# A change to a kernel

A Trainium2 kernel in raw Bass. Each change is traced through the code before it is run; then its result is given, and at the end why.

## The inputs

From the reference program:

~~~python
kernel_name = 'mk_cond_seq_d4_seqx_r8_cfd7d5'
~~~

The reference program's inputs, by name, type and shape:

~~~text
x: float32 [16, 128, 128]
condB_dt: float32 [16]
itok_B_34_63: int32 [16]
fside_Bx16xSxS_0: float32 [16, 16, 128, 128]
condB_gatescore: float32 [16]
condB_safetyscore: float32 [16]
mask_Bx1xSxS_bk0: bool [16, 1, 128, 128]
L0_cond_A_grid: float32 [2, 128, 128]
L0_cond_B_grid: float32 [3, 128, 128]
L1_cond_W_ada: float32 [128, 256]
L1_cond_b_ada: float32 [256]
L1_cond_Wq: float32 [128, 128]
L1_cond_bq: float32 [128]
L1_cond_Wk: float32 [128, 128]
L1_cond_bk: float32 [128]
L1_cond_Wv: float32 [128, 128]
L1_cond_bv: float32 [128]
L1_cond_Wo: float32 [128, 128]
L1_cond_bo: float32 [128]
L1_cond_W1: float32 [128, 512]
L1_cond_b1: float32 [512]
L1_cond_W2: float32 [512, 128]
L1_cond_b2: float32 [128]
L1_cond_g2: float32 [128]
L1_cond_beta2: float32 [128]
L2_cond_Wq: float32 [128, 128]
L2_cond_bq: float32 [128]
L2_cond_Wk: float32 [128, 128]
L2_cond_bk: float32 [128]
L2_cond_Wv: float32 [128, 128]
L2_cond_bv: float32 [128]
L2_cond_Wo: float32 [128, 128]
L2_cond_bo: float32 [128]
L2_cond_W1: float32 [128, 512]
L2_cond_b1: float32 [512]
L2_cond_W2: float32 [512, 128]
L2_cond_b2: float32 [128]
L2_cond_gamma1: float32 [128]
L2_cond_beta1: float32 [128]
L2_cond_gamma2: float32 [128]
L2_cond_beta2: float32 [128]
L3_cond_U: float32 [128, 32]
L3_cond_V: float32 [128, 32]
L3_cond_safety_bias: float32 [128]
L3_cond_gate_w1: float32 [32, 128]
L3_cond_gate_b1: float32 [32]
L3_cond_gate_w2: float32 [1, 32]
L3_cond_gate_b2: float32 [1]
L3_cond_resp_w: float32 [128, 32]
L3_cond_resp_b: float32 [128]
~~~

## The kernel

This version passes the check below. Parts that the changes do not touch are left out, as marked.

~~~python
from contextlib import ExitStack
import numpy as np
import concourse.bass as bass
from concourse import mybir
F32 = mybir.dt.float32
BF16 = mybir.dt.bfloat16
I32 = mybir.dt.int32
U32 = mybir.dt.uint32
U8 = mybir.dt.uint8
ALU = mybir.AluOpType
ACT = mybir.ActivationFunctionType
AX = mybir.AxisListType
ds = bass.ds
B, S, D, H, DH, FF = 16, 128, 128, 16, 8, 512
GB = 4
NG = B // GB
GW = GB * D
PR = H // 2
HU = H // 2
UW = HU * S
# ... lines 21 to 24 left out
HROWS = SLOTS * DH
TOK = B * S
LN_EPS = 1e-5
GS_EPS = 1e-8
NEG = -1e30
ISQ = float(DH) ** -0.5
MAGIC = 0x5F3759DF
C_ID, C_PD1, C_ND1, C_HD2, C_CAUS, C_FREQ, C_PHASE, C_QUART, C_GSM = 0, 128, 256, 384, 512, 640, 641, 642, 643
C_ALL = C_GSM + 2 * R
V_BADA, V_G2, V_BETA2, V_B1, V_GA1, V_BE1, V_GA2, V_BE2, V_B1B = 0, 2, 3, 4, 8, 9, 10, 11, 12
V_ALL = 16
def constants():
    c = np.zeros((128, C_ALL), np.float32)
    n = S
# ... lines 39 to 51 left out
    c[:, C_CAUS:C_CAUS + 128] = np.where(np.tril(np.ones((n, n), bool)), 0.0, NEG)
# ... lines 53 to 59 left out
def build(nc, a, out):
    ctx = ExitStack()
    with ctx:
# ... lines 63 to 66 left out
        X = sb("X", [128, B, D])
# ... lines 68 to 70 left out
        KS = sb("KS", [128, PR, 2, TOK], BF16)
        FS = sb("FS", [128, 4, HU, S])
        VP = sb("VP", [128, 2, H, 32])
        MSK = sb("MSK", [128, B, S], BF16)
        CST = sb("CST", [128, C_ALL])
        IDB = sb("IDB", [128, 128], BF16)
        CAUS = sb("CAUS", [128, 128], BF16)
# ... lines 78 to 102 left out
        NI = sb("NI", [128, B], I32)
        NY = sb("NY", [128, B])
        MX = sb("MX", [128, 4, HU])
        RSUM = sb("RSUM", [128, H])
# ... lines 107 to 113 left out
        P = ctx.enter_context(nc.psum_tensor("P", [128, 8, 512], F32))
        QKD = nc.dram_tensor("qk_parts", (2, 2, 3, 128, TOK), BF16, kind="Internal").ap()
        ident = CST[:, C_ID:C_ID + 128]
        pD1T = CST[:, C_PD1:C_PD1 + 128]
        nD1T = CST[:, C_ND1:C_ND1 + 128]
        hD2T = CST[:, C_HD2:C_HD2 + 128]
# ... lines 120 to 137 left out
        TI = early(128, B).bitcast(I32)
# ... lines 139 to 141 left out
        MU8 = early(1040, B * S // 4).bitcast(U8).rearrange("q (b k) -> q b k", b=B)
# ... lines 143 to 146 left out
        gws = sb("gws", [128, 16])
# ... lines 148 to 160 left out
        xn = work(0, 2, GB, D)
# ... lines 162 to 165 left out
        SE = work(0, 4, HU, S)
        pT = work(4096, 2, HU, S)
        cs = work(6144, 2, 2 * S)
# ... lines 169 to 174 left out
        ld_const, ld_vec, ld_w, ld_gs, ld_mask, ld_row = (sem(f"ld_{n}") for n in ("const", "vec", "w", "gs", "mask", "row"))
        f_landed = [sem(f"f_landed{g}") for g in range(NG)]
        fs_landed = [sem(f"fs_landed{k}") for k in range(5)]
        gs_dot, gs_norm, gs_step, gs_chain = sem("gs_dot"), sem("gs_norm"), sem("gs_step"), sem("gs_chain")
        su_pe, su_dve, su_act = sem("setup_pe"), sem("setup_dve"), sem("setup_act")
        zeros_set, mask_set, vrp_turned = sem("zeros_set"), sem("mask_set"), sem("biases_turned")
        s_prod, s_fT, s_fTp, s_H, s_U, s_df, s_stage, s_x0 = (sem(n) for n in (
            "stencil_products", "f_transposed", "fT_products", "H_ready", "U_ready", "df_ready", "stage_ready", "x_ready"))
        stats_st, stats_done, newton = sem("stats_st"), sem("stats_done"), sem("newton")
        p_norm, p_T, p_xT, p_back, p_nat, p_q, p_qf, p_r, p_q2, p_q3, p_v = (sem(n) for n in (
            "normed", "transposed", "xT_ready", "x_back", "x_natural", "qkv_ready", "qk_evacuated", "qk_rest", "qk_second",
# ... lines 186 to 188 left out
        rm_pe, rm_dve, su_chain, gs_mask, gs_inv, gs_pool = sem("resp_matrix_pe"), sem("resp_matrix_dve"), sem("setup_chain"), sem("gs_masked"), sem("gs_inverse"), sem("gs_pool")
        gs_log, ada_in, grt_ready = sem("gs_log"), sem("ada_weights_used"), sem("grt_ready")
        a_qk, a_add, a_max, a_sub, a_exp, a_T, a_pT, a_pv, a_cs, a_ct, a_rs, a_ctx, a_vp = (sem(n) for n in (
            "scores_ready", "biased", "max_ready", "shifted", "exp_done", "probs_transposed", "probsT_ready", "pv_done",
            "ctxT_copied", "ctx_back", "rowsum_inv", "ctx_ready", "v_padded"))
        o_cp, o_T, o_cT, o_wo, o_res, o_bo = (sem(n) for n in (
            "ctx_staged", "ctx_T", "ctxT_ready", "wo_done", "x1_ready", "x1_bias"))
        m_n, m_T, m_hT, m_f, m_g, m_y, m_t, m_u, m_d, m_x = (sem(n) for n in (
            "ff_normed", "ff_T", "ff_hT", "ff_up", "ff_gelu", "ff_down", "ff_biased", "ff_sum", "ff_diff", "ff_x"))
        r_cp, r_T, r_hT, r_pl, r_m, r_g1, r_h1, r_g2, r_ba, r_st, r_t, r_o, r_out = (sem(n) for n in (
            "l3_staged", "l3_T", "l3_hT", "l3_pooled", "l3_resp", "l3_gate1", "l3_h1", "l3_gate2", "l3_base", "l3_strength",
            "l3_biased", "l3_out", "out_written"))
        GS = R // 2
        N_CONST = 5 * 16
        N_VEC = 16 * 16
# ... lines 204 to 210 stand in the diff
            sp.dma_start(CST[:, :], a["consts"]).then_inc(ld_const, 16)
            sp.dma_start(GRID[:, 0:2, :], a["L0_cond_A_grid"].rearrange("c x y -> x c y")).then_inc(ld_const, 16)
            sp.dma_start(GRID[:, 2:5, :], a["L0_cond_B_grid"].rearrange("c x y -> x c y")).then_inc(ld_const, 16)
            sp.dma_start(DTB[:, :], a["condB_dt"][None, :].to_broadcast([128, B])).then_inc(ld_const, 16)
            sp.dma_start(TI, a["itok_B_34_63"][None, :].to_broadcast([128, B])).then_inc(ld_const, 16)
# ... lines 216 to 221 stand in the diff
            for name, at, n in vecs:
                sp.dma_start(VR[at:at + n, :], a[name].rearrange("(n d) -> n d", n=n)).then_inc(ld_vec, 16)
            sp.dma_start(GB1[:, :], a["L3_cond_gate_b1"][:, None], allow_slow_non_contiguous=True).then_inc(ld_vec, 16)
            for i, name in enumerate(("L1_cond_bq", "L1_cond_bk", "L2_cond_bq", "L2_cond_bk")):
                sp.dma_start(VRP[i:i + 1, :], a[name][None, :]).then_inc(ld_vec, 16)
            sp.dma_start(WADA, a["L1_cond_W_ada"]).then_inc(ld_vec, 16)
            sp.dma_start(LW[0:R, :], a["L3_cond_gate_w1"]).then_inc(ld_vec, 16)
            for l in range(2):
                n = f"L{l + 1}_cond_"
                sp.dma_start(WQ0[:, l, 0, :], a[n + "Wq"]).then_inc(ld_w, 16)
# ... lines 232 to 234 left out
                sp.dma_start(W1[:, l, :], a[n + "W1"]).then_inc(ld_w, 16)
                sp.dma_start(W2[:, l, :, :], a[n + "W2"].rearrange("(c f) d -> f c d", c=NF)).then_inc(ld_w, 16)
            sp.dma_start(W2G[:, :], a["L3_cond_gate_w2"].rearrange("a b -> b a"), allow_slow_non_contiguous=True).then_inc(ld_w, 16)
            sp.dma_start(GB2[:, :], a["L3_cond_gate_b2"][None, :].to_broadcast([128, 1])).then_inc(ld_w, 16)
            for l in range(2):
                n = f"L{l + 1}_cond_"
                sp.dma_start(BVB[:, l, :], a[n + "bv"][None, :].to_broadcast([128, D])).then_inc(ld_row, 16)
                sp.dma_start(BOB[:, l, :], a[n + "bo"][None, :].to_broadcast([128, D])).then_inc(ld_row, 16)
                sp.dma_start(B2B[:, l, :], a[n + "b2"][None, :].to_broadcast([128, D])).then_inc(ld_row, 16)
            sp.dma_start(CB[:, 0, :], a["L3_cond_resp_b"][None, :].to_broadcast([128, D])).then_inc(ld_row, 16)
# ... lines 245 to 251 stand in the diff
                    sp.dma_start(dst, a["fside_Bx16xSxS_0"][u // 2, HU * (u % 2):HU * (u % 2) + HU, rows, :].rearrange("h q k -> q h k"))\
                      .then_inc(fs_landed[min(u, 4)], 16)
            sp.dma_start(gsb[:, 0, 0, :], a["L3_cond_U"]).then_inc(ld_gs, 16)
            sp.dma_start(gsb[:, 0, 1, :], a["L3_cond_V"]).then_inc(ld_gs, 16)
            sp.dma_start(LR[:, :], a["L3_cond_resp_w"]).then_inc(ld_gs, 16)
            def stacks(l):
                def parts(g):
                    sp.wait_ge(p_q3, 2 * (NG * l + g + 1))
                    for m in range(2):
                        sp.dma_start(QKD[l, m, :, :, g * GW:(g + 1) * GW].rearrange("s r t -> r s t"), qp[:, g % 2, m, :, :])\
                          .then_inc(parts_out[g % 2], 16)
                def gather(g, some=range(6)):
# ... lines 264 to 270 stand in the diff
                    if (l or g) and 0 in some:
                        sp.wait_ge(stacks_in, N_STACK * (NG * l + g))
                    for k in some:
                        h2, part = k // 3, k % 3
                        s0, n = ((0, 3), (3, 3), (6, 2))[part]
                        rows = slice(64 * h2 + DH * s0, 64 * h2 + DH * (s0 + n))
                        sp.dma_start(QS[rows, :, cols],
                                     QKD[l, 0, part:part + 1, 64 * h2:64 * h2 + 64, cols].rearrange("s (d r) t -> s d r t", r=PR)
                                     .to_broadcast([n, DH, PR, GW])).then_inc(stacks_in, 16)
                        sp.dma_start(KS[rows, :, h2, cols],
                                     QKD[l, 1, 0:n, 64 * h2:64 * h2 + 64, cols].rearrange("s (d r) t -> s d r t", r=PR)).then_inc(stacks_in, 16)
# ... lines 282 to 309 left out
            sp.wait_ge(r_out, 16 * NG)
        @block.gpsimd
        def _(pool):
            def products():
                for g in range(NG):
                    par = g % 2
                    f4 = fS[:, g, :].rearrange("p (b y) -> p b y", b=GB)
                    pool.wait_ge(f_landed[g], 16)
                    if g >= 2:
                        pool.wait_ge(s_df, g - 1)
# ... lines 320 to 325 stand in the diff
                src = V[:, ds(b, 1), :].rearrange("k o (r e) -> k (o r) e", r=PR)
                for h2 in range(2):
                    pool.tensor_copy(vp5[:, PR * par:PR * par + PR, h2, h2, 0:DH], src[:, :, DH * h2:DH * h2 + DH]).then_inc(a_vp, 1)
            def pad_first(l, b):
                src = V[:, b, :].rearrange("k (r e) -> k r e", r=PR)
                for h2 in range(2):
                    pool.tensor_copy(vp5[:, PR * b:PR * b + PR, h2, h2, 0:DH], src[:, :, DH * h2:DH * h2 + DH]).then_inc(a_vp, 1)
            def shift(u, c):
# ... lines 334 to 356 stand in the diff
            def gs_turn(k, par):
                s, d = gsb[:, par, :, :], gsb[:, 1 - par, :, :]
                pool.wait_ge(gs_mask, k + 1)
                pool.tensor_tensor(gpr[:, :, :], gcm[:, :, 1:R], s[:, :, 0:1].to_broadcast([128, 2, R - 1]), ALU.mult).then_inc(gs_pool, 1)
                pool.wait_ge(gs_inv, 2 * k + 1)
                pool.tensor_tensor(d[:, :, R - 1], s[:, :, 0], gws[:, 6:8], ALU.mult).then_inc(gs_pool, 1)
                pool.wait_ge(gs_inv, 2 * k + 2)
                pool.wait_ge(gs_pool, 3 * k + 1)
                pool.tensor_tensor(gpr[:, :, :], gpr[:, :, :], gws[:, 8:10, None].to_broadcast([128, 2, R - 1]), ALU.mult).then_inc(gs_pool, 1)
                pool.wait_ge(gs_pool, 3 * k + 3)
# ... lines 367 to 397 left out
        def _(pe):
            mm, tr = nc.tensor.matmul, nc.tensor.transpose
            pe.wait_ge(ld_const, N_CONST)
# ... lines 401 to 443 left out
            def project(l):
                pe.wait_ge(ld_w, N_W)
                def turn(g):
                    n, par = NG * l + g + 1, g % 2
                    pe.wait_ge(p_norm, n)
                    if g >= 2:
                        pe.wait_ge(p_xT, n - 2)
                        if l == 0:
                            pe.wait_ge(p_nat, g - 1)
                    for j in range(GB):
                        ins = tr(P[:, par, D * j:D * j + D], xn[:, par, j, :], ident)
                    ins.then_inc(p_T, 1)
                if l == 0:
                    pe.wait_ge(s_fTp, 3 * NG)
                    pe.wait_ge(s_U, NG)
                else:
                    pe.wait_ge(m_g, NF * NG)
# ... lines 461 to 467 stand in the diff
                    elif g == 0 and l:
                        pe.wait_ge(m_t, NG - 1)
                    elif g == 0:
                        pe.wait_ge(su_act, 8)
                    pe.wait_ge(p_xT, n)
                    if l == 0:
                        for j in range(GB):
                            ins = tr(P[:, par, D * j:D * j + D], xT[:, par, D * j:D * j + D], ident)
                        ins.then_inc(p_back, 1)
                    if g >= 2:
                        pe.wait_ge(p_qf, 4 * (n - 2))
                        pe.wait_ge(p_v, n - 2)
                    for m in range(2):
                        mm(P[:, 2 + 2 * par + m, :], WQK[:, l, m, :], xT[:, par, :], start=True, stop=True).then_inc(p_q, 1)
# ... lines 482 to 487 stand in the diff
                    if l or not isinstance(u, int) or u >= 2:
                        pe.wait_ge(a_add, u - 1)
                    b = 2 * i + c // 2
                    if c == 0:
                        pe.wait_ge(stacks_in, N_STACK * (NG * l + 1 + i // 2))
                    for k in range(2):
                        bank = P[:, 2 * (c % 2) + k, :]
                        mask = CAUS[:, None, :] if l else MSK[:, ds(b, 1), :]
                        mm(bank, IDB[:, :], mask.to_broadcast([128, 4, S]), start=True, stop=False, skip_group_check=True)
                        for r in range(2):
                            pr = 4 * (c % 2) + 2 * k + r
                            ins = mm(bank[:, 256 * r:256 * r + 256], QS[:, pr, ds(b * S, S)], KS[:, pr, :, ds(b * S, S)],
# ... lines 500 to 513 left out
                def transposes(u, c):
# ... lines 515 to 517 left out
                    for hh in range(HU):
                        ins = tr(P[:, 4 + hh // 4, S * (hh % 4):S * (hh % 4) + S], SE[:, c, hh, :], ident)
                    ins.then_inc(a_T, 1)
                def back(b, par):
# ... lines 522 to 526 left out
                    for m in range(2):
                        ins = tr(P[:, 7, S * m:S * m + S], cs[:, par, S * m:S * m + S], ident)
                    ins.then_inc(a_ct, 1)
                def pv(u, c, b):
# ... lines 531 to 535 left out
                    for h2 in range(2):
                        for r in range(4):
                            hh = 2 * r + h2
                            ins = mm(P[32 * r:32 * r + 32, 6, S * (c % 2):S * (c % 2) + S],
                                     VP[:, (c // 2) % 2, HU * (c % 2) + hh, :], pT[:, c % 2, hh, :],
                                     start=(h2 == 0), stop=(h2 == 1), skip_group_check=True)
                    ins.then_inc(a_pv, 1)
                def slot(i, c):
                    def live(lag):
                        return not isinstance(i, int) or 0 <= 4 * i + c - lag < NU
                    u = base + 4 * i + c
                    if live(0):
                        scores(u, i, c)
                    if live(3):
                        transposes(u - 3, (c + 1) % 4)
                    if c % 2 == 0 and live(6):
                        back(2 * i + c // 2 - 3, (c // 2 + 1) % 2)
                    if c % 2 and live(0):
                        gs_dots(GS * l + 2 * i + c // 2, i, c)
                    if live(4):
# ... lines 556 to 590 left out
            def feed_forward(l):
                def turn(g):
                    n = NG * l + g + 1
                    pe.wait_ge(m_n, n)
                    if g >= 2:
                        pe.wait_ge(m_hT, n - 2)
                    for j in range(GB):
                        ins = tr(P[:, g % 2, D * j:D * j + D], cS[:, g % 2, j, :], ident)
                    ins.then_inc(m_T, 1)
                def up(g):
                    n = NG * l + g + 1
                    pe.wait_ge(m_hT, n)
                    for f in range(NF):
                        if g:
                            pe.wait_ge(m_g, NF * (n - 2) + f + 1)
                        elif f < 2:
# ... lines 607 to 618 left out
                turn(0)
                turn(1)
                up(0)
                for g in range(1, NG):
                    if g + 1 < NG:
                        turn(g + 1)
# ... lines 625 to 638 left out
            def response_matrix(k):
# ... lines 640 to 645 left out
                else:
# ... lines 647 to 649 left out
                    elif k == 2:
                        ins = mm(P[:, 1, 128:128 + R], BST, BST[:, 0:R], start=True, stop=True)
                    elif k == 3:
# ... lines 653 to 656 left out
            for l in range(2):
                project(l)
                if l == 0:
                    pe.wait_ge(mask_set, 3)
                    pe.wait_ge(zeros_set, 4)
# ... lines 662 to 665 left out
            def turn(g):
                pe.wait_ge(m_x, NG + g + 1)
                if g == 1:
                    pe.wait_ge(rm_dve, 5)
                if g >= 2:
                    pe.wait_ge(r_hT, g - 1)
                for j in range(GB):
                    ins = tr(P[:, g % 2, D * j:D * j + D], X[:, GB * g + j, :], ident)
                ins.then_inc(r_T, 1)
# ... lines 675 to 677 left out
            turn(0)
            for g in range(NG):
                par = g % 2
                if g + 1 < NG:
                    turn(g + 1)
# ... lines 683 to 696 left out
        def _(act):
            af = nc.scalar.activation
            act.wait_ge(ld_const, N_CONST)
# ... lines 700 to 705 left out
            af(VRT[:, :].rearrange("n (h d r) -> n h d r", h=2, d=DH),
               VRP[:, :].rearrange("n (r h d) -> n h d r", h=2, d=DH), ACT.Copy).then_inc(vrp_turned, 1)
            act.wait_ge(ld_w, N_W)
            for l in range(2):
                for m in range(2):
                    af(WQK[:, l, m, :].rearrange("k (h d r) -> k h d r", h=2, d=DH),
                       WQ0[:, l, m, :].rearrange("k (r h d) -> k h d r", h=2, d=DH), ACT.Copy).then_inc(su_act, 1)
# ... lines 713 to 717 left out
            def project(l):
                def evac(g):
                    n, par = NG * l + g + 1, g % 2
                    act.wait_ge(p_T, n)
                    if g >= 2:
                        act.wait_ge(p_q, 3 * (n - 2))
                    if l == 0:
                        for j in range(GB):
                            b = GB * g + j
                            ins = af(xT[:, par, D * j:D * j + D], P[:, par, D * j:D * j + D], ACT.Identity,
                                     bias=ADA[:, 1, b:b + 1], scale=ADA[:, 0, b:b + 1])
                    else:
                        ins = af(xT[:, par, :], P[:, par, :], ACT.Identity, bias=COL[:, V_BE1:V_BE1 + 1],
                                 scale=COL[:, V_GA1:V_GA1 + 1])
                    ins.then_inc(p_xT, 1)
# ... lines 733 to 739 stand in the diff
                    for m in range(2):
                        act.wait_ge(p_q, 3 * (n - 1) + m + 1)
                        if m == 0 and g >= 2:
                            act.wait_ge(p_q3, 2 * (n - 2))
                            act.wait_ge(parts_out[par], 32 * (2 * l + g // 2))
                        for dst in (qf[:, par, m, :], qp[:, par, m, 0, :]):
                            af(dst, P[:, 2 + 2 * par + m, :], ACT.Identity, bias=BQK[:, 2 * l + m:2 * l + m + 1],
                               scale=ISQ if m == 0 else 1.0).then_inc(p_qf, 1)
# ... lines 748 to 753 stand in the diff
                    act.wait_ge(gs_mask, u + 1)
                    af(gws[:, 2:4], gcm[:, :, 0], ACT.Ln).then_inc(gs_log, 1)
                    act.wait_ge(gs_log, u + 1)
                    af(gws[:, 0:2], gws[:, 2:4], ACT.Exp, scale=0.5).then_inc(gs_norm, 1)
                def exps(u, c):
                    act.wait_ge(a_add if l else a_sub, u + 1)
                    af(SE[:, c, :, :], SE[:, c, :, :], ACT.Exp).then_inc(a_exp, 1)
                def evac(u, c):
                    act.wait_ge(a_T, u + 1)
                    if isinstance(u, int) and u == base:
                        act.wait_ge(parts_out[0], 32 * (NG // 2) * (l + 1))
                    if l or not isinstance(u, int) or u >= 2:
                        act.wait_ge(a_pv, u - 1)
                    af(pT[:, c % 2, :, :].rearrange("p h k -> p (h k)"), P[:, 4:6, :].rearrange("p a k -> p (a k)"), ACT.Copy).then_inc(a_pT, 1)
                def context(b, par):
                    act.wait_ge(a_pv, base + 2 * b + 2)
                    af(cs[:, par, :], P[:, 6, 0:2 * S], ACT.Copy).then_inc(a_cs, 1)
                def slot(i, c):
                    def live(lag):
                        return not isinstance(i, int) or 0 <= 4 * i + c - lag < NU
                    u = base + 4 * i + c
                    if c % 2 == 0 and live(1):
                        gs_norm_of(GS * l + 2 * i + c // 2 - 1)
                    if live(3):
                        evac(u - 3, (c - 3) % 4)
                    if live(1):
                        exps(u - 1, (c - 1) % 4)
                    if c % 2 and live(5):
# ... lines 782 to 798 left out
            def feed_forward(l):
                sc, bi, b1 = ((V_G2, V_BETA2, V_B1), (V_GA2, V_BE2, V_B1B))[l]
                def evac(g):
                    n = NG * l + g + 1
                    act.wait_ge(m_T, n)
                    if g >= 2:
                        act.wait_ge(m_f, NF * (n - 2))
                    af(cT[:, g % 2, :], P[:, g % 2, :], ACT.Identity, bias=COL[:, bi:bi + 1], scale=COL[:, sc:sc + 1]).then_inc(m_hT, 1)
                evac(0)
                evac(1)
                for g in range(NG):
                    n = NG * l + g + 1
                    if 0 < g < NG - 1:
                        evac(g + 1)
# ... lines 813 to 823 left out
            def evac(g):
                act.wait_ge(r_T, g + 1)
                if g >= 2:
                    act.wait_ge(r_m, g - 1)
                    act.wait_ge(r_pl, g - 1)
                af(cT[:, g % 2, :], P[:, g % 2, :], ACT.Copy).then_inc(r_hT, 1)
            evac(0)
            for g in range(NG):
                par, n = g % 2, g + 1
                if g + 1 < NG:
                    evac(g + 1)
# ... lines 835 to 837 left out
                af(pl[0:R, par, 4:4 + GB], P[0:R, 4 + par, 0:GB], ACT.Relu, bias=GB1[:, 0:1], scale=1.0 / S).then_inc(r_h1, 1)
# ... lines 839 to 843 left out
        def _(dve):
# ... lines 845 to 850 left out
            dve.wait_ge(ld_const, N_CONST)
            link(v.tensor_copy(EMB[:, 0, :], TI))
            link(v.tensor_scalar(EMB[:, 1, :], EMB[:, 0, :], 40.0, None, ALU.mult))
            link(v.tensor_scalar(EMB[:, 2, :], EMB[:, 1, :], CST[:, C_FREQ:C_FREQ + 1], None, ALU.mult))
            link(v.tensor_scalar(EMB[:, 3, :], EMB[:, 2, :], float(1 / (2 * np.pi)), CST[:, C_QUART:C_QUART + 1], ALU.mult, ALU.add))
            link(v.tensor_scalar(EMB[:, 3, :], EMB[:, 3, :], 12582912.0, None, ALU.add))
            link(v.tensor_scalar(EMB[:, 3, :], EMB[:, 3, :], -12582912.0, None, ALU.add))
# ... lines 858 to 860 left out
            link(v.scalar_tensor_tensor(EMB[:, 4, :], EMB[:, 3, :], -c1, EMB[:, 2, :], ALU.mult, ALU.add))
            link(v.scalar_tensor_tensor(EMB[:, 4, :], EMB[:, 3, :], -c2, EMB[:, 4, :], ALU.mult, ALU.add))
            link(v.scalar_tensor_tensor(EMB[:, 4, :], EMB[:, 3, :], -c3, EMB[:, 4, :], ALU.mult, ALU.add))
            link(v.tensor_scalar(EMB[:, 4, :], EMB[:, 4, :], CST[:, C_PHASE:C_PHASE + 1], None, ALU.add))
# ... lines 865 to 872 left out
            def rstd(k, half):
                def nl(ins):
                    newton_at[0] += 1
                    ins.then_inc(newton, 1)
                    dve.wait_ge(newton, newton_at[0])
                h = slice(half * B // 2, (half + 1) * B // 2)
                dve.wait_ge(stats_done, B * (k - 1) + (half + 1) * B // 2)
                me, mo, se, so = ST6[:, h, 1], ST6[:, h, 4], ST6[:, h, 2], ST6[:, h, 5]
                mean2, dev, r, x, g0, y = MV[:, h, 0], MV[:, h, 1], RS[:, h], NT[:, h], NI[:, h], NY[:, h]
                nl(v.tensor_tensor(dev, me, mo, ALU.subtract))
                nl(v.tensor_tensor(r, se, so, ALU.add))
                nl(v.scalar_tensor_tensor(dev, dev, 0.25, dev, ALU.mult, ALU.mult))
                nl(v.tensor_scalar(r, r, 1.0 / D, LN_EPS, ALU.mult, ALU.add))
                nl(v.tensor_tensor(x, r, dev, ALU.add))
                nl(v.tensor_scalar(g0, x.bitcast(I32), 1, None, ALU.arith_shift_right))
                nl(v.tensor_scalar(y.bitcast(I32), g0, -1.0, float(MAGIC), ALU.mult, ALU.add))
                nl(v.tensor_tensor(mean2, me, mo, ALU.add))
                for _ in range(3):
                    nl(v.tensor_tensor(r, y, y, ALU.mult))
                    nl(v.scalar_tensor_tensor(r, r, -0.5, x, ALU.mult, ALU.mult))
                    nl(v.scalar_tensor_tensor(y, r, 1.5, y, ALU.add, ALU.mult))
                nl(v.scalar_tensor_tensor(NMR[:, h], mean2, -0.5, y, ALU.mult, ALU.mult))
            def normed(dst, src, g, done):
                for j in range(GB):
                    b = GB * g + j
                    ins = v.tensor_scalar(dst[:, g % 2, j, :], src[:, b, :], NY[:, b:b + 1], NMR[:, b:b + 1], ALU.mult, ALU.add)
                ins.then_inc(done, 1)
            def vectors():
                dve.wait_ge(su_pe, 2)
                v.tensor_copy(W1T[:, :], P[:, 7, 0:R])
                v.tensor_copy(COL[:, :], P[:, 7, 64:64 + V_ALL]).then_inc(su_chain, 1)
                chain[0] += 1
                for m in range(2):
                    v.tensor_scalar(BQK[:, m:4:2], P[:, 7, 128 + m:132:2], 1.0 if m else ISQ, None, ALU.mult)
                dve.wait_ge(su_chain, chain[0])
                v.tensor_scalar(COL[:, V_BADA:V_BADA + 1], COL[:, V_BADA:V_BADA + 1], 1.0, None, ALU.add).then_inc(su_dve, 1)
            def stencil_products(g):
                par = g % 2
                dve.wait_ge(s_fT, g + 1)
                if g >= 2:
# ... lines 913 to 926 stand in the diff
                    dve.wait_ge(s_df, NG - 1)
                    normed(xn, X, 0, p_norm)
                dve.wait_ge(s_df, g + 1)
                for j in range(GB):
                    b = GB * g + j
# ... lines 932 to 948 stand in the diff
                    dve.wait_ge(su_act, 8)
                for g in range(NG):
                    par, n = g % 2, NG * l + g + 1
                    grp = slice(GB * g, GB * g + GB)
                    if l == 0:
                        dve.wait_ge(p_back, n)
                        v.tensor_tensor(X[:, grp, :], four(P[:, par, :]), BOB[:, 0:1, :].to_broadcast([128, GB, D]), ALU.add).then_inc(p_nat, 1)
                    for m in range(2):
                        dve.wait_ge(p_qf, 4 * (n - 1) + 2 * m + 2)
                        if n > 1:
                            dve.wait_ge(p_q3, 2 * (n - 2) + m + 1)
                        v.tensor_tensor(qr[:, m, :], qf[:, par, m, :], qp[:, par, m, 0, :], ALU.subtract).then_inc(p_r, 1)
                    dve.wait_ge(p_q, 3 * n)
                    v.tensor_tensor(V[:, grp, :], four(P[:, 6 + par, :]), BVB[:, l:l + 1, :].to_broadcast([128, GB, D]), ALU.add).then_inc(p_v, 1)
# ... lines 963 to 981 stand in the diff
                    u = base + 4 * i + c
                    k = GS * l + 2 * i + c // 2
                    ps = P[:, 2 * (c % 2):2 * (c % 2) + 2, :].rearrange("p a (h k) -> p (a h) k", k=S)
                    if live(0):
                        dve.wait_ge(a_qk, u + 1)
                        if l or not isinstance(u, int) or u >= 4:
                            dve.wait_ge(a_T, u - 3)
                        if l == 0:
                            if isinstance(i, int) and 4 * i + c in (4, 5):
                                dve.wait_ge(fs_landed[4], 64)
                                bias = FS2[:, c, :, :]
                            else:
                                dve.wait_ge(fs_landed[c], 32 * (i + 1 if c >= 2 or isinstance(i, int) and i == 0 else i))
                                bias = FS[:, c, :, :]
                            v.tensor_tensor(SE[:, c, :, :], ps, bias, ALU.add).then_inc(a_add, 1)
# ... lines 997 to 1003 stand in the diff
                            v.tensor_reduce(MX[:, c, :], SE[:, c, :, :], AX.X, ALU.max).then_inc(a_max, 1)
# ... lines 1005 to 1020 stand in the diff
                for k in range(8):
                    slot(k // 4, k % 4)
                with dve.Fori(2, B // 2) as i:
                    for c in range(4):
                        slot(i, c)
                x1 = V if l else X
                slot(NU // 4, 0)
                if l:
                    dve.wait_ge(a_vp, 2 * B * 2)
# ... lines 1030 to 1035 left out
                dve.wait_ge(p_norm, NG * (l + 1))
                rstd(2 * l + 2, 0)
                normed(cS, x1, 0, m_n)
                normed(cS, x1, 1, m_n)
                out_projection(l, 2)
                out_projection(l, 3)
            def out_projection(l, g):
# ... lines 1043 to 1046 left out
                if l == 0:
                    v.tensor_tensor(X[:, grp, :], ps, X[:, grp, :], ALU.add).then_inc(o_res, 1)
                else:
                    v.tensor_tensor(V[:, grp, :], ps, BOB[:, 1:2, :].to_broadcast([128, GB, D]), ALU.add).then_inc(o_bo, 1)
                    dve.wait_ge(o_bo, g + 1)
                    v.tensor_tensor(V[:, grp, :], V[:, grp, :], X[:, grp, :], ALU.add).then_inc(o_res, 1)
                dve.wait_ge(o_res, n)
                for j in range(GB):
                    stats(V if l else X, GB * g + j)
            def feed_forward(l):
                x1 = V if l else X
                rstd(2 * l + 2, 1)
                for g in range(2, NG):
                    dve.wait_ge(m_T, NG * l + g - 1)
                    normed(cS, x1, g, m_n)
                for g in range(NG):
                    par, n = g % 2, NG * l + g + 1
                    grp = slice(GB * g, GB * g + GB)
                    dve.wait_ge(m_y, n)
                    v.tensor_tensor(yS[:, par, :, :], four(P[:, 6 + par, :]), B2B[:, l:l + 1, :].to_broadcast([128, GB, D]), ALU.add).then_inc(m_t, 1)
                    dve.wait_ge(m_t, n)
                    if l == 0:
                        v.tensor_tensor(X[:, grp, :], yS[:, par, :, :], X[:, grp, :], ALU.add).then_inc(m_x, 1)
                        dve.wait_ge(m_x, n)
                        for j in range(GB):
                            stats(X, GB * g + j)
                        if g == 1:
                            dve.wait_ge(m_n, NG)
# ... lines 1075 to 1080 stand in the diff
                        v.tensor_tensor(yS[:, par, :, :], zS[:, par, :, :], X[:, grp, :], ALU.subtract).then_inc(m_d, 1)
                        dve.wait_ge(m_d, g + 1)
                        for j in range(GB):
                            b = GB * g + j
                            ins = v.scalar_tensor_tensor(X[:, b, :], yS[:, par, j, :], GATE[:, b:b + 1], X[:, b, :], ALU.mult, ALU.add)
                        ins.then_inc(m_x, 1)
                        for k in ((0,), (1, 2), (3,), (4,))[g]:
                            response_matrix(k)
            def response_matrix(k):
                dve.wait_ge(rm_pe, k + 1)
# ... lines 1091 to 1100 left out
            link(v.tensor_tensor(CB[:, 0, :], CB[:, 0, :], CB[:, 1, :], ALU.add))
            dve.wait_ge(su_act, 9)
            for g in range(NG):
# ... lines 1104 to 1107 left out
                v.tensor_reduce(pl[:, par, 0:GB], four(cT[:, par, :]), AX.X, ALU.add).then_inc(r_pl, 1)
                dve.wait_ge(r_m, n)
                v.tensor_tensor(yS[:, par, :, :], four(P[:, 2 + par, :]), CB[:, 0:1, :].to_broadcast([128, GB, D]), ALU.add).then_inc(r_t, 1)
                dve.wait_ge(r_ba, n)
                v.tensor_tensor(pl[:, par, 12:12 + GB], pl[:, par, 8:8 + GB], MOD[:, GB * g:GB * g + GB], ALU.mult).then_inc(r_st, 1)
# ... lines 1113 to 1116 left out
                for j in range(GB):
                    ins = v.scalar_tensor_tensor(zS[:, par, j, :], yS[:, par, j, :], pl[:, par, 12 + j:13 + j], X[:, GB * g + j, :], ALU.mult, ALU.add)
                ins.then_inc(r_o, 1)
_INS = ['x', 'condB_dt', 'itok_B_34_63', 'fside_Bx16xSxS_0', 'condB_gatescore', 'condB_safetyscore', 'mask_Bx1xSxS_bk0',
# ... lines 1121 to 1124 left out
def kernel(**inputs):
# ... lines 1126 to 1132 left out
    host["mask_Bx1xSxS_bk0"] = host["mask_Bx1xSxS_bk0"].view(_np.int32)
# ... lines 1134 to 1137 left out
    out = nc.dram_tensor("out_0", (B, S, D), F32, kind="ExternalOutput").ap()
# ... lines 1139 to 1141 left out
~~~

## The check

Each version is built for the chip and then run in the instruction-level simulator with its race detector on. The run must end, and the outputs must be finite and agree with the reference within bounds. A version can fail by a data race, a semaphore race, a deadlock, NaN or inf, wrong values, a read of memory that it has not written, or a refusal by the build. The simulator fills memory that was never written with NaN and refuses most reads of bytes that still belong to an earlier tile. The race detector takes semaphore waits and drains, with what follows from them, as order. Queue order serves between TensorE's matmuls and transposes, except in the row-tile case below; on another engine it does not order a compute instruction's write after an earlier compute instruction's read, whatever the distance. It also counts as data races, when nothing orders them, two engines on one PSUM bank and 32-partition quadrant, reads included; two matmuls from different row tiles of one tiling mode into one bank and quadrant; and two Pool instructions in which different Q7 cores both read or both write the same 16 partitions, the cores being counted from each operand's start partition. A wait on an engine's compute instruction covers its earlier compute instructions. Most reads of SBUF or PSUM bytes last written under another tensor's name are refused, padding included.

## Change 1, to the kernel above

~~~diff
--- before.py
+++ after.py
@@ -204,7 +204,7 @@
         N_STACK = 12 * 16
         N_GS = 3 * 16
         N_W = 14 * 16
-        N_ROW = 11 * 16
+        N_ROW = 10 * 16
         block = ctx.enter_context(nc.Block())
         @block.sync
         def _(sp):
@@ -216,6 +216,7 @@
             for g in range(NG):
                 sp.dma_start(fS[:, g, :].rearrange("p (b y) -> p b y", b=GB),
                              a["x"][GB * g:GB * g + GB].rearrange("b x y -> x b y")).then_inc(f_landed[g], 16)
+            sp.dma_start(MU8.bitcast(I32), a["mask_Bx1xSxS_bk0"].rearrange("b o q k -> q b (o k)")).then_inc(ld_mask, 16)
             vecs = [("L1_cond_b_ada", V_BADA, 2), ("L1_cond_g2", V_G2, 1), ("L1_cond_beta2", V_BETA2, 1), ("L1_cond_b1", V_B1, 4),
                     ("L2_cond_gamma1", V_GA1, 1), ("L2_cond_beta1", V_BE1, 1), ("L2_cond_gamma2", V_GA2, 1),
                     ("L2_cond_beta2", V_BE2, 1), ("L2_cond_b1", V_B1B, 4)]
@@ -245,7 +246,6 @@
             sp.dma_start(CB[:, 1, :], a["L3_cond_safety_bias"][None, :].to_broadcast([128, D])).then_inc(ld_row, 16)
             sp.dma_start(GATE[:, :], a["condB_gatescore"][None, :].to_broadcast([128, B])).then_inc(ld_row, 16)
             sp.dma_start(SAFE[:, :], a["condB_safetyscore"][None, :].to_broadcast([128, B])).then_inc(ld_row, 16)
-            sp.dma_start(MU8.bitcast(I32), a["mask_Bx1xSxS_bk0"].rearrange("b o q k -> q b (o k)")).then_inc(ld_row, 16)
             for u in range(6):
                 for rows in (slice(0, 64), slice(64, 128)):
                     dst = FS[rows, u, :, :] if u < 4 else FS2[rows, u - 4, :, :]
@@ -264,7 +264,7 @@
                     cols = slice(g * GW, (g + 1) * GW)
                     if g == 0:
                         if l == 0:
-                            sp.wait_ge(zeros_set, 3)
+                            sp.wait_ge(zeros_set, 4)
                         else:
                             sp.wait_ge(a_qk, NU)
                     sp.wait_ge(parts_out[g % 2], 32 * ((NG // 2) * l + g // 2 + 1))
@@ -320,6 +320,22 @@
                     for dst, m in ((AF, 0), (BFv, 2)):
                         pool.tensor_tensor(dst[:, par, :].rearrange("p (b y) -> p b y", b=GB), f4,
                                            GRID[:, m:m + 1, :].to_broadcast([128, GB, D]), ALU.mult).then_inc(s_prod, 1)
+            pool.wait_ge(ld_const, N_CONST)
+            products()
+            vp5 = VP[:, :, :, :].rearrange("k p (r h2) (w e) -> k (p r) h2 w e", h2=2, w=2)
+            pool.memset(VP[:, :, :, :], 0.0).then_inc(zeros_set, 1)
+            pool.wait_ge(zeros_set, 1)
+            for h2 in range(2):
+                pool.memset(vp5[:, :, h2, h2, DH:DH + 1], 1.0).then_inc(mask_set, 1)
+                pool.wait_ge(mask_set, h2 + 1)
+            pool.tensor_scalar(CAUS[:, :], CST[:, C_CAUS:C_CAUS + 128], 1.0, 0.0, ALU.mult, ALU.add).then_inc(zeros_set, 1)
+            pool.wait_ge(zeros_set, 2)
+            pool.wait_ge(ld_mask, 16)
+            pool.tensor_scalar(MSK[:, :, :], MU8, NEG, 0.0, ALU.mult, ALU.add).then_inc(mask_set, 1)
+            pool.wait_ge(mask_set, 3)
+            pool.memset(KS[0:64, :, 1, :].bitcast(U32), 0).then_inc(zeros_set, 1)
+            pool.wait_ge(zeros_set, 3)
+            pool.memset(KS[64:128, :, 0, :].bitcast(U32), 0).then_inc(zeros_set, 1)
             def pad_v(l, b, par):
                 u = NU * l
                 pool.wait_ge(a_pv, u + 2 * b - 2)
@@ -334,23 +350,6 @@
                 pool.wait_ge(a_max, u + 1)
                 pool.tensor_tensor(SE[:, c, :, :], SE[:, c, :, :],
                                    MX[:, c, :, None].to_broadcast([128, HU, S]), ALU.subtract).then_inc(a_sub, 1)
-            pool.wait_ge(ld_const, N_CONST)
-            products()
-            pool.memset(VP[:, :, :, :], 0.0).then_inc(zeros_set, 1)
-            pool.wait_ge(zeros_set, 1)
-            pool.memset(KS[0:64, :, 1, :].bitcast(U32), 0).then_inc(zeros_set, 1)
-            pool.wait_ge(zeros_set, 2)
-            pool.memset(KS[64:128, :, 0, :].bitcast(U32), 0).then_inc(zeros_set, 1)
-            pool.wait_ge(zeros_set, 3)
-            vp5 = VP[:, :, :, :].rearrange("k p (r h2) (w e) -> k (p r) h2 w e", h2=2, w=2)
-            for h2 in range(2):
-                pool.memset(vp5[:, :, h2, h2, DH:DH + 1], 1.0).then_inc(mask_set, 1)
-                pool.wait_ge(mask_set, h2 + 1)
-            pool.tensor_scalar(CAUS[:, :], CST[:, C_CAUS:C_CAUS + 128], 1.0, 0.0, ALU.mult, ALU.add).then_inc(zeros_set, 1)
-            pool.wait_ge(zeros_set, 4)
-            pool.wait_ge(ld_row, N_ROW)
-            pool.tensor_scalar(MSK[:, :, :], MU8,
-                               NEG, 0.0, ALU.mult, ALU.add).then_inc(mask_set, 1)
             pool.wait_ge(p_v, NG)
             pad_first(0, 0)
             pad_first(0, 1)
@@ -461,7 +460,7 @@
                 turn(0)
                 for g in range(NG):
                     n, par = NG * l + g + 1, g % 2
-                    if g + 1 < NG:
+                    if g + 1 < NG and g != 1:
                         turn(g + 1)
                     if g == 1:
                         pe.wait_ge(*((m_t, NG) if l else (s_stage, NG)))
@@ -482,6 +481,8 @@
                     for j in range(GB):
                         ins = mm(P[:, 6 + par, D * j:D * j + D], xT[:, par, D * j:D * j + D], WV[:, l, :], start=True, stop=True)
                     ins.then_inc(p_q, 1)
+                    if g == 1:
+                        turn(2)
             def attention(l):
                 base = NU * l
                 def scores(u, i, c):
@@ -733,7 +734,7 @@
                 evac(0)
                 for g in range(NG):
                     n, par = NG * l + g + 1, g % 2
-                    if g + 1 < NG:
+                    if g + 1 < NG and g != 1:
                         evac(g + 1)
                     if n == 1:
                         act.wait_ge(s_stage, NG)
@@ -748,6 +749,8 @@
                     for m in range(2):
                         act.wait_ge(p_r, 2 * (n - 1) + m + 1)
                         af(qp[:, par, m, 1, :], qr[:, m, :], ACT.Copy).then_inc(p_q2, 1)
+                    if g == 1:
+                        evac(2)
             def attention(l):
                 base = NU * l
                 def gs_norm_of(u):
@@ -913,14 +916,16 @@
                     dve.wait_ge(s_df, g - 1)
                 for m in (2, 0, 1):
                     v.tensor_tensor(four(fT[:, par, m, :]), four(P[:, par, :]), GRT[:, m:m + 1, :].to_broadcast([128, GB, D]), ALU.mult).then_inc(s_fTp, 1)
-            stencil_products(0)
-            for g in range(NG):
+            def subtract_flux(g):
                 par = g % 2
-                if g + 1 < NG:
-                    stencil_products(g + 1)
                 dve.wait_ge(s_H, g + 1)
                 dve.wait_ge(s_prod, 2 * g + 2)
                 v.tensor_tensor(AF[:, par, :], AF[:, par, :], P[:, 2 + par, :], ALU.subtract).then_inc(s_U, 1)
+            stencil_products(0)
+            stencil_products(1)
+            subtract_flux(0)
+            for g in range(NG):
+                par = g % 2
                 if g == NG - 1:
                     vectors()
                     rstd(1, 0)
@@ -932,17 +937,18 @@
                     ins = v.scalar_tensor_tensor(X[:, b, :], P[:, 4 + par, D * j:D * j + D],
                                                  DTB[:, b:b + 1], fS[:, g, D * j:D * j + D], ALU.mult, ALU.add)
                 ins.then_inc(s_stage, 1)
+                if g + 1 < NG:
+                    subtract_flux(g + 1)
                 dve.wait_ge(s_stage, g + 1)
                 v.tensor_scalar(X[:, GB * g:GB * g + GB, :], X[:, GB * g:GB * g + GB, :], 0.0, None, ALU.max).then_inc(s_x0, 1)
                 dve.wait_ge(s_x0, g + 1)
+                if g + 2 < NG:
+                    stencil_products(g + 2)
                 for j in range(GB):
                     stats(X, GB * g + j)
             def project(l):
-                normed(xn, X, 1, p_norm)
-                rstd(2 * l + 1, 1)
-                for g in range(2, NG):
-                    dve.wait_ge(p_T, NG * l + g - 1)
-                    normed(xn, X, g, p_norm)
+                if l == 0:
+                    normed(xn, X, 1, p_norm)
                 if l == 0:
                     dve.wait_ge(ld_row, N_ROW)
                     dve.wait_ge(mask_set, 3)
@@ -963,19 +969,27 @@
                     for m in range(2):
                         dve.wait_ge(p_q2, 2 * (n - 1) + m + 1)
                         v.tensor_tensor(qp[:, par, m, 2, :], qr[:, m, :], qp[:, par, m, 1, :], ALU.subtract).then_inc(p_q3, 1)
+                    if g == 0:
+                        rstd(2 * l + 1, 1)
+                        for later in range(2, NG):
+                            dve.wait_ge(p_T, NG * l + later - 1)
+                            normed(xn, X, later, p_norm)
             def attention(l):
                 base = NU * l
                 def gs_copy(k, i, c):
                     dve.wait_ge(gs_dot, k + 1)
                     v.tensor_tensor(gcm[:, :, :], P[:, 7, 256:256 + 2 * R].rearrange("p (m c) -> p m c", m=2),
                                     CST[:, None, ds(C_GSM + k, R)].to_broadcast([128, 2, R]), ALU.mult).then_inc(gs_mask, 1)
-                def gs_scale(k):
-                    dve.wait_ge(gs_norm, k + 1)
-                    v.tensor_scalar(gws[:, 4:6], gws[:, 0:2], GS_EPS, None, ALU.add).then_inc(gs_chain, 1)
-                    dve.wait_ge(gs_chain, k + 1)
-                    v.reciprocal(gws[:, 6:8], gws[:, 4:6]).then_inc(gs_inv, 1)
-                    dve.wait_ge(gs_inv, 2 * k + 1)
-                    v.tensor_tensor(gws[:, 8:10], gws[:, 6:8], gws[:, 6:8], ALU.mult).then_inc(gs_inv, 1)
+                def gs_scale(k, step):
+                    if step == 0:
+                        dve.wait_ge(gs_norm, k + 1)
+                        v.tensor_scalar(gws[:, 4:6], gws[:, 0:2], GS_EPS, None, ALU.add).then_inc(gs_chain, 1)
+                    elif step == 1:
+                        dve.wait_ge(gs_chain, k + 1)
+                        v.reciprocal(gws[:, 6:8], gws[:, 4:6]).then_inc(gs_inv, 1)
+                    else:
+                        dve.wait_ge(gs_inv, 2 * k + 1)
+                        v.tensor_tensor(gws[:, 8:10], gws[:, 6:8], gws[:, 6:8], ALU.mult).then_inc(gs_inv, 1)
                 def slot(i, c):
                     def live(lag):
                         return not isinstance(i, int) or 0 <= 4 * i + c - lag < NU
@@ -997,7 +1011,7 @@
                         else:
                             v.tensor_reduce(MX[:, c, :], ps, AX.X, ALU.max).then_inc(a_max, 1)
                     if c % 2 == 0 and live(1):
-                        gs_scale(k - 1)
+                        gs_scale(k - 1, 0)
                     if live(0):
                         if l == 0:
                             dve.wait_ge(a_add, u + 1)
@@ -1005,16 +1019,22 @@
                         else:
                             dve.wait_ge(a_max, u + 1)
                             v.tensor_tensor(SE[:, c, :, :], ps, MX[:, c, :, None].to_broadcast([128, HU, S]), ALU.subtract).then_inc(a_add, 1)
+                    if c % 2 == 0 and live(1):
+                        gs_scale(k - 1, 1)
+                    if c % 2 == 0 and live(6):
+                        row_sums(2 * i + c // 2 - 3)
+                    if c % 2 == 0 and live(1):
+                        gs_scale(k - 1, 2)
                     if c % 2 == 0 and live(6):
                         context(2 * i + c // 2 - 3)
                     if c % 2 and live(0):
                         gs_copy(k, i, c)
+                ct = P[:, 7, 0:2 * S].rearrange("p (h e) -> p h e", h=H)
+                def row_sums(b):
+                    dve.wait_ge(a_ct, B * l + b + 1)
+                    v.reciprocal(RSUM[:, :], ct[:, :, DH]).then_inc(a_rs, 1)
                 def context(b):
-                    n = B * l + b
-                    ct = P[:, 7, 0:2 * S].rearrange("p (h e) -> p h e", h=H)
-                    dve.wait_ge(a_ct, n + 1)
-                    v.reciprocal(RSUM[:, :], ct[:, :, DH]).then_inc(a_rs, 1)
-                    dve.wait_ge(a_rs, n + 1)
+                    dve.wait_ge(a_rs, B * l + b + 1)
                     dst = CTX[:, b, :] if isinstance(b, int) else CTX[:, ds(b, 1), :].rearrange("p o d -> p (o d)")
                     v.tensor_tensor(dst.rearrange("p (h d) -> p h d", h=H), ct[:, :, 0:DH],
                                     RSUM[:, :, None].to_broadcast([128, H, DH]), ALU.mult).then_inc(a_ctx, 1)
@@ -1075,6 +1095,7 @@
                             rstd(3, 0)
                             dve.wait_ge(m_T, NG)
                             normed(xn, X, 0, p_norm)
+                            normed(xn, X, 1, p_norm)
                     else:
                         v.tensor_tensor(zS[:, par, :, :], yS[:, par, :, :], V[:, grp, :], ALU.add).then_inc(m_u, 1)
                         dve.wait_ge(m_u, g + 1)
~~~

### Trace

1. Hunks in order.
- `N_ROW` goes from 11·16 to 10·16.
- The mask DMA into `MU8` moves ahead of the vecs and increments `ld_mask`; its `ld_row` form is removed.
- SP's gather wait on `zeros_set` goes from 3 to 4.
- Pool setup is reordered: `VP`, ones, `CAUS`, `MSK`, then both `KS` memsets.
- PE `turn(2)` and ACT `evac(2)` move to the end of trip g=1 (banks 0/1, `xT`, `p_T`, `p_xT`).
- DVE stencil: `subtract_flux` is split out; `stencil_products` runs two groups ahead.
- DVE `project`: `rstd(2l+1, 1)` and `normed` of groups 2, 3 move to the end of g=0 (`NY`, `NMR`, `xn`).
- `gs_scale` is split in three; `row_sums` is split from `context` (`RSUM`, bank 7).
- `normed(xn, X, 1, p_norm)` for l=1 moves into `feed_forward(0)`, g==1.

2. Counts. The printed `ld_row` DMAs are 6 + 2 `CB` + `GATE` + `SAFE` = 10, which matches 160. `ld_mask` is declared, has one printed increment of 16 and a Pool wait at 16. `zeros_set` increments: `VP` 1, `CAUS` 2, `KS` 3, `KS` 4, each waited on before the next is issued. SP at 4 covers both `KS` memsets, PE at 4 covers `CAUS`. `mask_set` still goes 1, 2, 3.

3. Removed Pool waits. `zeros_set` 4 and `ld_row` are gone. The `KS` memsets at partitions 0 and 64 are separated by `zeros_set` 3. The last memset is followed by `pool.wait_ge(p_v, NG)` and `pad_first`, with no wait on `zeros_set` 4. `pad_first` writes `VP` from partition 0 and reads `V`; the memset writes only partitions 64–127 through cores counted from 64. The check's rule concerns different cores writing the same 16 partitions: the memset's cores 0–3 write partitions 64–127, while `pad_first`'s cores 4–7 write them. Is there an order by another road? `p_v` 4 needs DVE g=3, after `p_qf` from ACT g=3, which waits `parts_out`, issued by SP. If SP issued gather(0), with its `zeros_set` 4 wait, before `parts(1)`, the order follows; lines 282–309 are left out. In the passing code the last setup instruction, the `MSK` write, started at partition 0, so this pairing is new. It stays open as a possible race.

4. `dve.wait_ge(mask_set, 3)` in `project(0)` no longer implies the `KS` memsets are done. DVE does not touch `KS`, so no access of its own rests on that.

5. Stencil order on DVE: sp(0), sp(1), sf(0); trip 0: stage 0, sf(1), max, sp(2); trip 1: stage 1, sf(2), sp(3); trip 2: sf(3); trip 3: `vectors`, `rstd(1,0)`, `normed` 0, stage 3. Semaphore increments keep their group order. sp(2) waits `s_df` 1, already waited in trip 0. sf(2) needs `s_H` 3, which needs sp(2), issued earlier, and `s_prod` 6, where Pool waits `s_df` 1. `rstd(1,0)` waits `stats_done` 8, from trips 0 and 1. The PE stencil waits (lines 401–443) are left out. The DVE dependencies printed form no cycle.

6. Does `normed` of group 1 read valid statistics? Group 1 is b=4–7, inside half 0. For l=0, `rstd(1,0)` precedes it. For l=1, `rstd(3,0)` precedes it, and `m_x` 2 has been waited for `X`. It writes `xn[:,1]`, floats 512–1023 of work, after `dve.wait_ge(m_T, NG)`. `yS` is still written at g=2, 3; its offset, and those of `cT` and the hidden tile, are left out, so an overlap with `xn[:,1]` cannot be tested.

7. Deadlock in `project`, l=0. DVE g=0 needs `p_back` 1, `p_qf` 2 and 4, `p_q` 3, `p_q2` 2, all from PE g=0 and ACT g=0. PE g=0 does `turn(1)`, needing `p_norm` 2, given before the loop. ACT `evac(1)` needs `p_T` 2. DVE then runs `rstd`, waits `p_T` 1 and 2, and raises `p_norm` to 4. PE g=1 runs without waiting on it, then `turn(2)` waits `p_norm` 3, `p_xT` 1, `p_nat` 1. PE g=2 runs `turn(3)`: `p_norm` 4, `p_xT` 2, `p_nat` 2 (DVE g=1, needing `p_back` 2, given). It then waits `p_xT` 3. `evac(2)` comes after ACT's g=1 copies, which need `p_r` 3, 4 from DVE g=1, needing `p_qf` 8 from ACT earlier in g=1. ACT g=2 `evac(3)` waits `p_T` 4 and `p_q` 6, both given. No cycle; l=1 shifts the counts by 4.

8. `normed(xn, X, later)` moved after the g=0 write of `X`. That write covers group 0 only. The later reads cover groups 2, 3, read before DVE g=2 overwrites `X[:, 8:12]`. Is that write after read on the same engine ordered? `dve.wait_ge(p_back, 3)` follows PE's `turn(2)`, which waited `p_norm` 3. Group 3: `p_back` 4 follows `turn(3)` and `p_norm` 4. Both close.

9. `rstd(2l+1, 1)` writes `NY`/`NMR` half 1 only, each step linked by `newton`. Its wait for l=0 is `stats_done` 16, for l=1 `16·2+16` = 48, both issued earlier. The `newton` count is Python-side and still sequential. `xn[:,0]` is rewritten after `p_T` n, `xn[:,1]` after `p_T` n+1. Does `xn` alias `qf`, `qp` or `qr`, now live? In the passing code PE's `turn(3)` read `xn[:,1]` while g=1 buffers were live, and `turn(2)` likewise near g=0; the offsets themselves are left out.

10. Banks 0/1. `turn(2)` writes bank 0 after `p_xT` 1 and `p_nat` 1. `evac(2)` writes `xT[:,0]` after `p_q` 3. DVE reads bank 0 for g=2 after `p_back` 3, which follows `p_xT` 3. ACT's `evac(3)` on bank 1 follows `p_T` 4, itself after `p_nat` 2.

11. `gs_scale` steps keep their waits: `gs_norm`, `gs_chain`, `gs_inv`. The writes to `gws[:, 6:10]` stand behind the `gs_norm` wait of step 0 on the same queue, so the chain through `gs_mask` to Pool's earlier reads is intact.

12. `row_sums` writes `RSUM` after `a_ct` n+1. The earlier `context` read `RSUM` with `a_ctx`. The closing order would be a PE wait in `back` (lines 522–526), left out; `back` overwrites bank 7 columns that `context` reads, so it needs `a_ctx`, and `row_sums` waits on `a_ct` exactly as before. `ct` is defined before any `slot` call. `context` has a new precondition: any call outside `slot` would wait `a_rs` for ever; lines 1030–1035 are left out, and `slot(NU // 4, 0)` uses the pair. With NU=32, `live(6)` holds at i=8 for c=0 (b=13), c=2 (b=14), and i=9, c=0 (b=15).

13. Weighing. No printed line gives a certain fault. The open items are the Pool pairing of step 3, the early write to `xn[:,1]` in step 6, and the unseen stencil waits. The riskiest new access is `normed(xn, X, 1, p_norm)` in `feed_forward(0)`, behind `dve.wait_ge(m_T, NG)`; the moved `X` reads close on `p_back`. The version is expected to pass, with a data race as the likeliest alternative.

Verdict before the run: it passes the check (chance of passing: 62 in 100).

### Result

The version failed with a data race.

~~~text
RaceCondition: Serialization hazard (Pool instruction with Q7 core 0 writing SBUF partitions 64-79 then Pool instruction with Q7 core 4 writing SBUF partitions 64-79): the earlier instruction is Pool instruction #20 and engine Pool is only synchronized with Pool instructions through #19 when the current instruction issues; two Q7 cores both reading, or both writing, the same 16 SBUF partitions at the same time can corrupt data and hang the Pool engine (seen on trn2 hardware). Make the Pool engine wait for the earlier instruction's completion before it issues the current one.
Earlier instruction:
I-381 :  PL Memset wait:S[zeros_set]>=3 out=[dt.uint32@KS_set+1048576:[[16384, 64], [2048, 8], [1, 1024]]] mode=Const constant=0  update:S[zeros_set]++1
Current instruction:
I-383 :  PL TensorCopy wait:S[v_ready]>=4 out=[dt.float32@VP_set:[[1024, 128], [64, 8], [1, 8]]] in=[dt.float32@V_set:[[2048, 128], [16, 8], [1, 8]]]  update:S[v_padded]++1
~~~

## Trying a fix

Step 3 found this pairing: the message's Pool instruction #20 is the `KS[64:128]` memset, core 0 on partitions 64-79, and the `VP` copy in `pad_first` puts core 4 there. Pool is synchronized only through #19, so it must wait for `zeros_set` 4.

~~~diff
--- before.py
+++ after.py
@@ -337,4 +337,5 @@
             pool.wait_ge(zeros_set, 3)
             pool.memset(KS[64:128, :, 0, :].bitcast(U32), 0).then_inc(zeros_set, 1)
+            pool.wait_ge(zeros_set, 4)
             def pad_v(l, b, par):
                 u = NU * l
~~~

The fourth increment of `zeros_set` comes from the last memset itself, so the wait holds every later Pool write until that memset has finished. It depends on no other engine and can close no cycle; no count changes. The remaining risk is a fault hidden behind this one, chiefly the early write of `xn[:, 1]` in `feed_forward(0)`, whose neighbours' offsets are left out. A pass is the likelier outcome. Chance of passing: 82 in 100.

The patched version passed the check.

The patched version passes, though it was not run on a chip. The run confirms that waiting on the memset's own increment cures the fault. No hunk was run alone. The new wait would serve as well directly before `pad_first(0, 0)`. The `xn[:, 1]` write raised no report.

## Why change 1 failed

The check counts Q7 cores from each operand's start partition, and two cores may not both write, or both read, the same 16 partitions unordered, even in different tensors. The Trainium skill's "GPSIMD Engine Reference" agrees that consecutive Pool instructions do not order the cores. Before the change, the memset was followed at once by `pool.wait_ge(zeros_set, 3)`, on its own increment. The wait on `p_v` carries no such order.

The trace in hindsight. Step 3 reached the right pair, then left it open because SP might issue `gather(0)` before `parts(1)` in lines that are left out. The run shows that no such order reaches `pad_first`.

Step 13 went wrong in the weighing. It named the `xn` write as the riskiest access and forecast a pass, so an unseen line was in effect counted as closing the race. The printed code pointed the other way: the changed block keeps a wait on its own increment after every other memset and `tensor_scalar` in it, and no printed chain leads from `zeros_set` 4 to `p_v` 4. A data race was the better forecast.

The suspicion of step 6, `normed(xn, X, 1, p_norm)` in `feed_forward(0)`, was not borne out: the patched version keeps that line and passes.

Step 7's "l=1 shifts the counts by 4" is true only of the semaphores raised once per group: `p_r`, `p_q2` and `p_q3` shift by 8, `p_q` by 12 and `p_qf` by 16, while `p_back` and `p_nat` are not used at l=1.

To carry over. When Pool instructions are reordered, check every two of them that both write, or both read, the same 16 partitions from starts that give those partitions to different cores: a wait that covers the earlier one, or an explicit drain, must come before the later one. A new pair that no printed wait or drain orders is best forecast as a race.
